# A change to a kernel

A Trainium2 kernel in raw Bass. Each change is traced through the code before it is run; then its result is given, and at the end why.

## The inputs

From the reference program:

~~~python
kernel_name = 'mk_flamingo_gated_d2_seqx_r8_1cd242'
~~~

The reference program's inputs, by name, type and shape:

~~~text
x: float32 [32, 128, 128]
ctx_1024: float32 [32, 77, 128]
g_xattn: float32 [2]
g_ffn: float32 [2]
L0_xattn_wq: float32 [128, 1024]
L0_xattn_wk: float32 [128, 1024]
L0_xattn_wv: float32 [128, 1024]
L0_xattn_wo: float32 [1024, 128]
L0_xattn_bo: float32 [128]
L0_xattn_w1: float32 [128, 512]
L0_xattn_b1: float32 [512]
L0_xattn_w2: float32 [512, 128]
L0_xattn_b2: float32 [128]
L0_xattn_ln1_g: float32 [128]
L0_xattn_ln1_b: float32 [128]
L0_xattn_ln2_g: float32 [128]
L0_xattn_ln2_b: float32 [128]
L0_ffn_gate_w: float32 [64, 128]
L0_ffn_gate_bias: float32 [64]
L0_ffn_Wg: float32 [64, 88, 128]
L0_ffn_Wu: float32 [64, 88, 128]
L0_ffn_Wd: float32 [64, 128, 88]
L0_ffn_Sg: float32 [176, 128]
L0_ffn_Su: float32 [176, 128]
L0_ffn_Sd: float32 [128, 176]
L1_xattn_Wq: float32 [32, 128]
L1_xattn_bq: float32 [32]
L1_xattn_Wk: float32 [32, 128]
L1_xattn_bk: float32 [32]
L1_xattn_Wv: float32 [128, 128]
L1_xattn_bv: float32 [128]
L1_ffn_scale: float32 [128]
L1_ffn_gate_w: float32 [16, 128]
L1_ffn_gate_b: float32 [16]
L1_ffn_mlp1_w: float32 [16, 256, 128]
L1_ffn_mlp1_b: float32 [16, 256]
L1_ffn_mlp2_w: float32 [16, 128, 128]
L1_ffn_mlp2_b: float32 [16, 128]
~~~

## The kernel

This version passes the check below. Parts that the changes do not touch are left out, as marked.

~~~python
import math
from contextlib import ExitStack
import numpy as np
import concourse.bass as bass
from concourse import mybir
F32 = mybir.dt.float32
BF16 = mybir.dt.bfloat16
I32 = mybir.dt.int32
U32 = mybir.dt.uint32
ALU = mybir.AluOpType
ACT = mybir.ActivationFunctionType
AX_X = mybir.AxisListType.X
P = 128
D = 128
B = 32
NC_CTX = 77
# ... lines 17 to 24 left out
CHUNKS = 2
TC = B // CHUNKS
G = 4
GC = TC // G
# ... lines 29 to 38 left out
class Steps:
    def __init__(self, sem, eng):
        self.sem, self.eng, self.base, self.k = sem, eng, 0, 0
    def done(self, ins):
        ins.then_inc(self.sem, 1)
        self.k += 1
    def wait(self):
        self.eng.wait_ge(self.sem, self.base + self.k)
    def step(self, ins):
        self.done(ins)
        self.wait()
    def loop(self, lo, hi, body, per):
        start = self.base + self.k
        with self.eng.Fori(lo, hi) as i:
# ... lines 53 to 56 left out
def build(nc, a):
    one = lambda i: bass.ds(i, 1)
    ctx = ExitStack()
    with ctx:
        def sb(name, shape, dt=F32):
            return ctx.enter_context(nc.sbuf_tensor("sb_" + name, shape, dt))
        def sem(name):
            return ctx.enter_context(nc.semaphore(name))
        X = sb("X", [P, B, D])
# ... lines 66 to 69 left out
        RW_ = sb("RW", [P, E * D])
        WD = RW_[0:EI, :].rearrange("p (e d) -> p e d", e=E)
        CTX = RW_[0:NC_CTX, 0:B * D].rearrange("p (b d) -> p b d", b=B)
# ... lines 73 to 93 left out
        TE = sb("TE", [P, CHUNKS, 2], I32)
        TER = sb("TER", [1, CHUNKS * SLOTS], I32)
        ZT = sb("ZT", [P, G * D])
        BS = sb("BS", [P, TC, 6])
# ... lines 98 to 105 left out
        PS = ctx.enter_context(nc.psum_tensor("PS", [P, 8, 512], F32))
# ... lines 107 to 131 left out
        CG = AW[0:NC_CTX, 0:512].rearrange("p (t n) -> p t n", t=G)
        CT = AW[:, 512:512 + G * NC_CTX]
        KP = AW[0:QK, 1024:1024 + G * NC_CTX]
        VP = AW[0:NC_CTX, 1536:2048].rearrange("p (t n) -> p t n", t=G)
        QP = AW[0:QK, 2048:2560]
        ZS = AW[0:NC_CTX, 2560:3072]
        HM = [A1[:, 512 * i:512 * (i + 1)] for i in range(2)]
        SG = [A1[:, 1024 + 512 * i:1536 + 512 * i] for i in range(2)]
        XTL = A1[:, 2048:2560]
        SX = [A1[:, 3072 + 512 * i:3584 + 512 * i] for i in range(2)]
        AT = A1[:, 4096:4608]
        RED = A1[:, 6656:6656 + D]
        LB = WGU[:, :, :].rearrange("p e n -> p (e n)")
        TT, ZB = LB[:, 0:2048], LB[:, 2048:4096]
        RTF = LB[0:48, 4096:6144]
        RTB = LB[:, 6144:7168].bitcast(BF16)
        GL, GO = (LB[:, 7168 + 320 * i:7488 + 320 * i].rearrange("p (t e) -> p t e", t=TC) for i in range(2))
        GM8 = LB[:, 7808:7936].rearrange("p (t e) -> p t e", t=TC)
        GD, GSA, GSB, GSEL = (LB[:, 7936 + 256 * i:8192 + 256 * i] for i in range(4))
        R48 = LB[:, 8960:9728].rearrange("p (t j e) -> p t j e", t=TC, j=3)
        HIB = LB[:, 9728:9856].bitcast(BF16).rearrange("p (t e) -> p t e", t=TC)
        GSUM = LB[:, 9856:9856 + TC]
# ... lines 154 to 162 stand in the diff
        a_z, a_vn, a_t, a_qk, a_q, a_k, a_sq, a_n2, a_rt, a_qn, a_kn = (sem("attn_" + n) for n in (
            "z", "vn", "zT", "zT_out", "q", "k", "squares", "sums", "roots", "qn", "kn"))
        a_qt, a_qte, a_p, a_pe, a_g, a_ge, a_o, a_y = (sem("attn_" + n) for n in (
            "qT", "qT_out", "p", "p_out", "g", "g_out", "o", "y"))
        m_z, m_t, m_te, m_h, m_he, m_o, m_x = (sem("mlp_" + n) for n in (
            "z", "zT", "zT_out", "h", "gelu", "o", "x"))
        r_z, r_zc, r_t, r_te, r_l, r_le, r_gu, r_si, r_h, r_o, r_x = (sem("rt_" + n) for n in (
            "z", "z_row", "zT", "zT_out", "logit", "logit_out", "gu", "silu", "h", "o", "x"))
        t_s, t_sel, t_rank, t_pos, t_te, t_ted, t_ter, t_rw = (sem("tab_" + n) for n in (
            "sigmoid", "chosen", "ranks", "pos", "slots", "slots_dram", "slots_row", "rows"))
        p_cp, p_sc = sem("pool_copy"), [sem(f"scatter{i}") for i in range(2)]
        e_ld = [sem(f"ex_load{i}") for i in range(4)]
        e_t, e_te, e_gu, e_si, e_h, e_ht, e_hte, e_y, e_ye = (sem("ex_" + n) for n in (
            "xT", "xT_out", "gu", "silu", "h", "hT", "hT_out", "y", "y_out"))
        e_st = [sem(f"ex_store{i}") for i in range(2)]
        l_g = [sem(f"l2_gather{i}") for i in range(4)]
        l_red, l_cg, l_fin, l_out = sem("l2_reduced"), sem("l2_ctx"), sem("l2_final"), sem("l2_stored")
        l_dve = sem("l2_hot")
        l_h, l_hm, l_sg, l_sx, l_bc, l_y = (sem("l2_" + n) for n in ("h", "hmin", "glu", "weighted", "bcast", "y"))
        n_z, n_t, n_te, n_q, n_qe, n_ct, n_cte, n_kv, n_kpe, n_vpe, n_s, n_se, n_sh, n_o = (sem("l2f_" + n) for n in (
            "z", "zT", "zT_out", "q", "q_out", "ctxT", "ctxT_out", "kv", "k_out", "v_out", "scores", "tanh",
            "sigmoid", "o"))
        n_x, n_z2, n_t2, n_t2e, n_g, n_d, n_de, n_r, n_rt, n_rte, n_acce, n_f = (sem("l2r_" + n) for n in (
            "x", "z", "zT", "zT_out", "gate", "diff", "silu", "weights", "wT", "wT_out", "sum_out", "sumT"))
        block = ctx.enter_context(nc.Block())
# ... lines 188 to 190 left out
        def chunk_tiles(c):
            return c * TC, (c + 1) * TC
# ... lines 193 to 199 left out
        def layer2_act(act):
            def attention(c):
                lo, hi = c * GC, (c + 1) * GC
# ... lines 203 to 218 left out
                with act.Fori(lo, hi - 1) as g:
# ... lines 220 to 222 left out
            def route(c):
                for i in range(GC):
                    act.wait_ge(n_t2, c * GC + i + 1)
# ... lines 226 to 230 left out
                for i in range(GC):
                    act.wait_ge(n_rt, c * GC + i + 1)
                    nc.scalar.activation(RTF[:, i * 512:(i + 1) * 512], bank(i, 1, 0, 48), ACT.Copy)
                    nc.scalar.activation(RTB[0:48, i * 512:(i + 1) * 512], bank(i, 1, 0, 48), ACT.Copy).then_inc(n_rte, 1)
            def experts(c):
                lo, hi = c * GC, (c + 1) * GC
                def sums(g):
                    act.wait_ge(l_y, g * E1 + (E1 + 2))
                    nc.scalar.activation(AT, PS[:, one(g % 2 + 4), :].rearrange("p a n -> p (a n)"),
                                         ACT.Copy).then_inc(n_acce, 1)
                def group(g, first=False):
                    for e in range(E1):
                        act.wait_ge(l_hm, g * E1 + (e + 3))
                        act.wait_ge(l_sx, g * E1 + (e + 1))
                        nc.scalar.activation(SG[e % 2], HM[e % 2], ACT.Silu, scale=ALPHA).then_inc(l_sg, 1)
                        if e == 1 and not first:
                            sums(g - 1)
                group(lo, True)
                with act.Fori(lo + 1, hi) as g:
                    group(g)
                sums(hi - 1)
            act.sem_inc(l_sg, 2)
            for c in range(CHUNKS):
# ... lines 254 to 266 stand in the diff
                        ins = v.tensor_scalar(ZT[:, t * D:(t + 1) * D], X[:, g * G + t, :], mean[:, one(i)],
                                              rstd[:, one(i)], ALU.subtract, ALU.mult)
                    ins.then_inc(n_z, 1)
                def values(g):
                    dve.wait_ge(n_kv, g + 1)
                    v.tensor_tensor(VP, bank(4, 1, 0, NC_CTX).rearrange("p (t n) -> p t n", t=G),
                                    ROWS[0:NC_CTX, R_BV:R_BV + D].unsqueeze(1).to_broadcast([NC_CTX, G, D]),
                                    ALU.add).then_inc(n_vpe, 1)
                def sigmoid(g):
                    dve.wait_ge(n_se, g + 1)
                    v.tensor_scalar(ZS, ZS, 0.5, 0.5, ALU.mult, ALU.add).then_inc(n_sh, 1)
                def x(g):
                    dve.wait_ge(n_o, g + 1)
                    tiles = bass.ds(g * G, G)
                    v.scalar_tensor_tensor(X[:, tiles, :], t3(bank(6)), TG[:, 2:3], X[:, tiles, :], ALU.mult,
                                           ALU.add).then_inc(n_x, 1)
                    dve.wait_ge(n_x, g + 1)
                    bn(X, BS, ([(g - lo) * G + t for t in range(G)], [g * G + t for t in range(G)]))
                z(lo)
                values(lo)
                dve.wait_ge(n_t, lo + 1)
                z(lo + 1)
                def body(g):
                    sigmoid(g)
                    dve.wait_ge(n_t, g + 2)
                    z(g + 2)
                    x(g)
                    values(g + 1)
                S.loop(lo, hi - 2, body, 1)
                sigmoid(hi - 2)
# ... lines 297 to 314 stand in the diff
                dve.wait_ge(n_z2, hi)
                S.wait()
                xc = X[:, c * TC:(c + 1) * TC, :]
                S.step(v.tensor_tensor(xc, xc, t1.unsqueeze(2).to_broadcast(sh), ALU.mult))
                S.done(v.tensor_tensor(xc, xc, t2.unsqueeze(2).to_broadcast(sh), ALU.subtract))
                dve.wait_ge(n_g, c + 1)
                S.step(v.tensor_tensor(GL[:, :, 0:E1], t3(bank(7)[:, 0:TC * E1], TC),
                                       ROWS[:, R_GB1:R_GB1 + E1].unsqueeze(1).to_broadcast([P, TC, E1]), ALU.add))
                for t in range(TC):
                    ins = v.max(GM8[:, t, :], GL[:, t, 0:E1])
                S.step(ins)
                S.step(v.tensor_tensor(t3(GD, TC), GL[:, :, 0:E1], GM8[:, :, 0:1].to_broadcast([P, TC, E1]),
                                       ALU.subtract))
                v.tensor_scalar(GD, GD, -1.0, None, ALU.add).then_inc(n_d, 1)
                S.step(v.memset(GM8[:, :, K1:8], GONE))
                for t in range(TC):
                    ins = v.match_replace(GO[:, t, :], GM8[:, t, :], GL[:, t, :], 2 * GONE)
                S.step(ins)
                S.done(v.tensor_scalar(t3(GSEL, TC), GO[:, :, 0:E1], 2 * GONE, None, ALU.is_equal))
                dve.wait_ge(n_de, c + 1)
                S.step(v.reciprocal(GSB, GSB))
                S.step(v.tensor_tensor(GSA, GSA, GSB, ALU.mult))
                S.step(v.tensor_tensor(GSA, GSA, GSEL, ALU.mult))
# ... lines 338 to 346 left out
            def experts(c):
                lo, hi = c * GC, (c + 1) * GC
                def x(g):
                    dve.wait_ge(n_f, g + 1)
                    tiles = bass.ds(g * G, G)
                    v.scalar_tensor_tensor(X[:, tiles, :], t3(bank(7)), TG[:, 3:4], X[:, tiles, :], ALU.mult, ALU.add).then_inc(l_fin, 1)
                def group(g, first=False):
                    for e in range(E1 + 2):
                        if e < E1:
                            dve.wait_ge(l_h, g * E1 + (e + 1))
                            dve.wait_ge(l_sg, g * E1 + (e + 1))
                            v.tensor_scalar(HM[e % 2], bank(e % 2), VEC[:, V_BM1 + e:V_BM1 + e + 1], LIMIT,
                                            ALU.add, ALU.min).then_inc(l_hm, 1)
                        if e >= 2:
                            k = e - 2
                            dve.wait_ge(l_sg, g * E1 + (k + 3))
                            dve.wait_ge(l_bc, g * E1 + (k + 1))
                            dve.wait_ge(l_y, g * E1 + (k + 1))
                            v.scalar_tensor_tensor(SX[k % 2], SG[k % 2], (LIMIT + 1.0) / ALPHA, bank(2 + k % 2),
                                                   ALU.mult, ALU.mult).then_inc(l_sx, 1)
                        if e == 5 and not first:
                            x(g - 1)
                        if c + 1 < CHUNKS and e >= 6 and e % 3 == 0 and e < 18:
                            r = e // 3 - 2
                            gathered(g * 4 + (TC + r), r, (c + 1) * TC)
# ... lines 372 to 377 stand in the diff
            dve.wait_ge(ld_l, 16 * 7)
            dve.sem_inc(l_hm, 2)
            dve.sem_inc(l_sx, 2)
            for i in range(2):
                dve.wait_ge(e_st[i], 16 * (SS // 2) * CHUNKS)
            S.done(v.memset(RTB, 0.0))
            S.done(v.memset(GL[:, :, E1:E1 + 4], GONE))
            for c in range(CHUNKS):
                attention(c)
                route(c)
                experts(c)
        def layer2_pe(pe):
            mm = nc.tensor.matmul
            def attention(c):
                lo, hi = c * GC, (c + 1) * GC
                def projections(g, first=False):
                    pe.wait_ge(n_z, g + 1)
                    for t in range(G):
                        ins = nc.tensor.transpose(PS[:, 0, t * P:(t + 1) * P], ZT[:, t * D:(t + 1) * D], ID)
                    ins.then_inc(n_t, 1)
                    pe.wait_ge(l_cg, g * 16 + 16)
                    for t in range(G):
# ... lines 400 to 427 left out
                with pe.Fori(lo, hi - 1) as g:
# ... lines 429 to 433 left out
            def route(c):
                for i in range(GC):
                    pe.wait_ge(n_z2, c * GC + i + 1)
# ... lines 437 to 439 left out
                for i in range(GC):
                    pe.wait_ge(n_t2e, c * GC + i + 1)
# ... lines 442 to 445 left out
                for i in range(GC):
# ... lines 447 to 450 left out
            def experts(c):
                lo, hi = c * GC, (c + 1) * GC
# ... lines 453 to 470 left out
                            pe.wait_ge(l_sx, g * E1 + (k + 1))
                            mm(bank(2 + k % 2), HOT[:, k * P:(k + 1) * P], cols(RTB, g), start=True,
                               stop=True).then_inc(l_bc, 1)
                        if e >= 3:
                            k = e - 3
                            pe.wait_ge(l_sx, g * E1 + (k + 3))
                            mm(acc(g), W2E[:, k, :], SX[k % 2], start=False, stop=(k == E1 - 1)).then_inc(l_y, 1)
                        if e == 2 and not first:
                            sums(g - 1)
                pe.wait_ge(n_rte, hi)
                group(lo, True)
                with pe.Fori(lo + 1, hi) as g:
                    group(g)
                sums(hi - 1)
            pe.wait_ge(ld_l, 16 * 7)
            pe.wait_ge(l_dve, 1)
            pe.sem_inc(l_y, 2)
            for c in range(CHUNKS):
                attention(c)
                route(c)
                experts(c)
        @block.sync
# ... lines 493 to 504 stand in the diff
            sp.dma_start(SGW[:, :, :], a["sgu"]).then_inc(ld_r, 16)
            sp.dma_start(SDW[:, :, :], a["sd"]).then_inc(ld_r, 16)
            sp.wait_ge(cbf, 1)
            for c in range(CHUNKS):
                z = ZERO.unsqueeze(1).to_broadcast([P, SLOTS, ROW])
                sp.dma_start(xs[c].rearrange("(s p) n -> p s n", p=P), z).then_inc(zeroed, 16)
            sp.dma_start(WGU[:, :, :], a["wgu"]).then_inc(ld_wgu, 16)
            for c in range(CHUNKS):
                sp.wait_ge(t_te, c + 1)
                sp.dma_start(te_d[c].rearrange("(p k) -> p k", k=2), TE[0:SLOTS // 2, c, :]).then_inc(t_ted, 16)
                sp.wait_ge(t_ted, 16 * (c + 1))
                sp.dma_start(TER[0:1, c * SLOTS:(c + 1) * SLOTS], te_d[c:c + 1, :]).then_inc(t_ter, 16)
            sp.wait_ge(a_y, B + 1)
            sp.dma_start(WD, a["wd"]).then_inc(ld_wd, 16)
            sp.wait_ge(t_rw, CHUNKS)
            for dst, name in ((W1E, "w1e"), (W2E, "w2e"), (WQT, "wqT1"), (WKT, "wkT1"), (WVT1, "wvT1"),
                              (GW1, "gw1"), (B2S, "b2s")):
                sp.dma_start(dst, a[name]).then_inc(ld_l, 16)
            sp.dma_start(HOTF, a["hot"]).then_inc(ld_hot, 16)
            def rows_of(t, step):
                return t[bass.ds(step * (G * P), G * P), :].rearrange("(p t) n -> p t n", p=P)
            for c in range(CHUNKS):
# ... lines 527 to 540 left out
                with sp.Fori(0, SS // 4 - 1) as q:
# ... lines 542 to 548 left out
            sp.dma_start(CG[:, :, :], a["ctx"][:, 0:G, :]).then_inc(l_cg, 16)
            for c in range(CHUNKS):
                lo, hi = c * GC, (c + 1) * GC
                with sp.Fori(lo + 1, hi + 1 if hi < NGR else hi) as g:
                    sp.wait_ge(n_ct, g)
                    sp.dma_start(CG[:, :, :], a["ctx"][:, bass.ds(g * G, G), :]).then_inc(l_cg, 16)
                with sp.Fori(lo, hi) as g:
                    sp.wait_ge(l_fin, g + 1)
                    sp.dma_start(a["out"][:, bass.ds(g * G, G), :], X[:, bass.ds(g * G, G), :]).then_inc(l_out, 16)
            sp.wait_ge(l_out, 16 * NGR)
        @block.gpsimd
        def _(pool):
            def rows(c):
# ... lines 562 to 564 left out
                with pool.Fori(c * GC, (c + 1) * GC) as g:
                    pool.wait_ge(r_z, g + 1)
                    dst = XR[:, bass.ds(g * G - c * TC, G), 0:D]
                    nc.gpsimd.tensor_copy(dst, ZT[:, :].rearrange("p (t d) -> p t d", t=G)).then_inc(r_zc, 1)
            def scatter(c):
                pool.wait_ge(t_rw, c + 1)
                pool.wait_ge(r_zc, (c + 1) * GC)
                pool.wait_ge(zeroed, 16 * CHUNKS)
                lo, _ = chunk_tiles(c)
# ... lines 574 to 580 left out
            def gather(c):
                lo, hi = chunk_tiles(c)
# ... lines 583 to 593 left out
            for c in range(CHUNKS):
                rows(c)
                scatter(c)
            for c in range(CHUNKS):
                gather(c)
        @block.scalar
        def _(act):
            S = Steps(astep, act)
            act.wait_ge(ld_c, 48)
# ... lines 603 to 606 left out
            def attention(c):
                lo, hi = chunk_tiles(c)
# ... lines 609 to 619 left out
                    act.wait_ge(a_k, b + 1)
                    nc.scalar.activation(SQK[0:NC_CTX, :], bank(3, 2, 0, NC_CTX), ACT.Square).then_inc(a_sq, 1)
                def roots(b, j):
                    act.wait_ge(a_n2, b * 2 + (1 + j))
                    h = slice(j * H, (j + 1) * H)
                    nc.scalar.activation(RN[:, h], N2[:, h], ACT.Sqrt).then_inc(a_rt, 1)
                def out2(ready, done, dst, b):
                    act.wait_ge(ready, b + 1)
                    nc.scalar.activation(dst, bank(5, 2), ACT.Copy).then_inc(done, 1)
                def g_out(b, j):
                    act.wait_ge(a_g, b * 2 + (1 + j))
                    nc.scalar.activation(GB[:, 512 * j:512 * (j + 1)], bank(5 + j), ACT.Copy).then_inc(a_ge, 1)
                qk_in(lo)
                q_sq(lo)
                roots(lo, 0)
                k_sq(lo)
                roots(lo, 1)
                with act.Fori(lo, hi - 1) as b:
                    qk_in(b + 1)
                    out2(a_qt, a_qte, QT, b)
                    q_sq(b + 1)
                    out2(a_p, a_pe, PB, b)
# ... lines 642 to 649 stand in the diff
                g_out(hi - 1, 1)
            def mlp(c):
                lo, hi = c * GC, (c + 1) * GC
                def z_out(g):
                    act.wait_ge(m_t, g + 1)
                    nc.scalar.activation(XT, bank(0), ACT.Identity, bias=VEC[:, V_LN2B:V_LN2B + 1],
                                         scale=VEC[:, V_LN2G:V_LN2G + 1]).then_inc(m_te, 1)
                def gelu(g):
                    for n in range(4):
                        act.wait_ge(m_h, g * 4 + (n + 1))
                        nc.scalar.activation(HT[:, n, :], bank(1 + n), ACT.Gelu,
                                             bias=VEC[:, V_B1 + n:V_B1 + n + 1]).then_inc(m_he, 1)
                z_out(lo)
                gelu(lo)
                with act.Fori(lo, hi - 1) as g:
                    z_out(g + 1)
                    gelu(g + 1)
            def route(c):
                lo, hi = c * GC, (c + 1) * GC
                def z_out(g):
                    act.wait_ge(r_t, g + 1)
                    nc.scalar.activation(XT, bank(0), ACT.Copy).then_inc(r_te, 1)
# ... lines 672 to 677 left out
                with act.Fori(lo, hi - 1) as g:
                    z_out(g + 1)
                    silus(g + 1)
                act.wait_ge(r_le, (c + 1) * GC)
                nc.scalar.activation(RS, RS, ACT.Sigmoid).then_inc(t_s, 1)
            def experts(c):
# ... lines 684 to 708 left out
                with act.Fori(0, (SS - 8) // 4) as q:
# ... lines 710 to 713 left out
                    body(i, i % 4)
                    i += 1
                silu(SS - 1, 1)
                y_out(SS - 3, 1)
                y_out(SS - 2, 0)
                y_out(SS - 1, 1)
            for c in range(CHUNKS):
                attention(c)
                mlp(c)
                route(c)
            for c in range(CHUNKS):
                experts(c)
            layer2_act(act)
        @block.vector
        def _(dve):
            v = nc.vector
            S = Steps(dstep, dve)
            v.memset(ZERO, 0.0)
            S.done(v.memset(N2[:], 1.0))
            S.done(v.memset(ONB[:], 1.0))
            S.done(v.memset(NT[:, 3, :], 1.0))
            dve.wait_ge(ld_c, 48)
# ... lines 736 to 742 stand in the diff
                S.step(v.tensor_scalar(dst.bitcast(I32), tmp.bitcast(I32), -1, 0x5F3759DF, ALU.mult, ALU.add))
                for _ in range(3):
                    S.step(v.scalar_tensor_tensor(tmp, dst, -0.5, dst, ALU.mult, ALU.mult))
                    S.step(v.tensor_tensor(tmp, tmp, src, ALU.mult))
                    S.step(v.scalar_tensor_tensor(dst, tmp, 1.5, dst, ALU.add, ALU.mult))
            def mean_rstd(stats, mean, rstd, var, t1):
                f = lambda k: stats[:, :, k]
                S.step(v.tensor_tensor(mean, f(1), f(4), ALU.add))
                S.done(v.tensor_scalar(mean, mean, 0.5, None, ALU.mult))
                S.step(v.tensor_tensor(t1, f(1), f(4), ALU.subtract))
                S.done(v.tensor_tensor(var, f(2), f(5), ALU.add))
                S.step(v.scalar_tensor_tensor(t1, t1, 0.25, t1, ALU.mult, ALU.mult))
                S.step(v.scalar_tensor_tensor(var, var, 1.0 / D, t1, ALU.mult, ALU.add))
                S.step(v.tensor_scalar(var, var, EPS, None, ALU.add))
                rsqrt(rstd, var, t1)
            def second_norm(var, rstd, both, t1, t2):
                S.step(v.tensor_scalar(t2, var, -EPS, None, ALU.add))
                S.step(v.tensor_tensor(t2, t2, rstd, ALU.mult))
                S.step(v.tensor_tensor(t2, t2, rstd, ALU.mult))
                S.step(v.tensor_scalar(t2, t2, EPS, None, ALU.add))
                rsqrt(both, t2, t1)
                S.step(v.tensor_tensor(both, both, rstd, ALU.mult))
            def bn(src, dst, places):
                v.memset(NT[:, 2, 0:1], 0.0)
                for i, j in zip(*places):
                    ins = v.bn_stats(dst[:, i, :], src[:, j, :])
# ... lines 769 to 774 stand in the diff
                    for j in range(G):
                        v.bn_stats(BSX[:, q * G + j, :], X[:, q * G + (lo + j), :])
                        ins = v.bn_stats(BSC[k, q * G + j, :], CTX[:, q * G + (lo + j), :])
                    S.done(ins)
                S.loop(0, TC // G, four, 1)
                S.wait()
                mean_rstd(BSX, STX[:, 0, :], STX[:, 1, :], var, t1)
                second_norm(var, STX[:, 1, :], STX[:, 2, :], t1, t2)
                mean_rstd(BSC[k], STC[:, 0, :], STC[:, 1, :], STC[:, 2, :], t1[k])
            def attention(c):
                lo, hi = chunk_tiles(c)
                meanx, rstdx, bothx = (STX[:, i, :] for i in range(3))
                meanc, rstdc = (STC[:, i, :] for i in range(2))
                def z(b):
                    i = b - lo
                    v.tensor_scalar(ZT[:, 0:D], X[:, b, :], meanx[:, one(i)], bothx[:, one(i)], ALU.subtract, ALU.mult)
                    v.tensor_scalar(ZC, CTX[:, b, :], meanc[:, one(i)], rstdc[:, one(i)],
                                    ALU.subtract, ALU.mult).then_inc(a_z, 1)
                def next_z(b):
                    dve.wait_ge(a_t, b)
                    z(b)
                def residual(b):
                    i = b - lo
                    S.step(v.tensor_scalar(Y[:, b, :], X[:, b, :], meanx[:, one(i)], rstdx[:, one(i)],
                                           ALU.subtract, ALU.mult))
                    S.done(v.tensor_tensor(Y[:, b, :], Y[:, b, :], ROWS[:, R_BO:R_BO + D], ALU.add))
                def vn(b):
                    i = b - lo
                    S.step(v.tensor_scalar(VN, CTX[:, b, :], meanc[:, one(i)], rstdc[:, one(i)],
# ... lines 804 to 806 left out
                def normalise(b, j, n, squares, src, dst, done):
                    h = slice(j * H, (j + 1) * H)
# ... lines 809 to 813 left out
                    S.step(v.reciprocal(RN[0:n, h], RN[0:n, h]))
                    v.tensor_tensor(dst.rearrange("p (h d) -> p h d", h=H), src.rearrange("p (h d) -> p h d", h=H),
                                    RN[0:n, h].unsqueeze(2).to_broadcast([n, H, DH]), ALU.mult).then_inc(done, 1)
                def queries(b):
                    normalise(b, 0, P, SQQ, bank(1, 2), QN, a_qn)
                def keys(b):
                    normalise(b, 1, NC_CTX, SQK[k, :], bank(3, 2, 0, NC_CTX), KN[k, :], a_kn)
                def y(b):
                    dve.wait_ge(a_o, b + 1)
                    v.tensor_tensor(Y[:, b, :], bank(7)[:, 0:D], Y[:, b, :], ALU.add).then_inc(a_y, 1)
                    dve.wait_ge(a_y, b + 2)
                    bn(Y, BS, ([b - lo], [b]))
                z(lo)
                vn(lo)
                queries(lo)
                keys(lo)
                next_z(lo + 1)
                def body(b, last=False):
                    if not last:
                        next_z(b + 2)
                    residual(b)
                    queries(b + 1)
# ... lines 836 to 851 stand in the diff
                        ins = v.tensor_scalar(ZT[:, t * D:(t + 1) * D], Y[:, g * G + t, :], mean[:, one(i)],
                                              rstd[:, one(i)], ALU.subtract, ALU.mult)
                    ins.then_inc(m_z, 1)
                def x(g):
                    dve.wait_ge(m_o, g + 1)
                    tiles = bass.ds(g * G, G)
                    tmp = TMP.rearrange("p (t d) -> p t d", t=G)
                    S.step(v.tensor_tensor(tmp, bank(5).rearrange("p (t d) -> p t d", t=G), Y[:, tiles, :], ALU.add))
                    S.step(v.tensor_tensor(tmp, tmp, ROWS[:, R_B2:R_B2 + D].unsqueeze(1).to_broadcast([P, G, D]),
                                           ALU.add))
                    v.scalar_tensor_tensor(X[:, tiles, :], tmp, TG[:, 0:1], X[:, tiles, :], ALU.mult,
                                           ALU.add).then_inc(m_x, 1)
                    dve.wait_ge(m_x, g + 2)
                    bn(X, BS, ([(g - lo) * G + t for t in range(G)], [g * G + t for t in range(G)]))
# ... lines 866 to 872 stand in the diff
                    z(g + 2)
# ... lines 874 to 881 stand in the diff
                    for i in range(2):
# ... lines 883 to 889 stand in the diff
                        ins = v.tensor_scalar(ZT[:, t * D:(t + 1) * D], X[:, g * G + t, :], mean[:, one(i)],
                                              rstd[:, one(i)], ALU.subtract, ALU.mult)
                    ins.then_inc(r_z, 1)
                def rest(g):
                    dve.wait_ge(r_l, g + 1)
                    v.tensor_copy(RS.rearrange("p (g n) -> p g n", g=GC)[:, g - lo, :], bank(7)[:, 0:G * E],
                                  ).then_inc(r_le, 1)
                    for n in range(2):
                        dve.wait_ge(r_si, g * 2 + (n + 1))
                        v.tensor_tensor(SHH[:, n, :], SIL[:, n, :], bank(2 + 2 * n, 1, 0, EI), ALU.mult).then_inc(r_h, 1)
                    dve.wait_ge(r_o, g + 1)
# ... lines 901 to 906 stand in the diff
                    z(g + 1)
                    rest(g)
                rest(hi - 1)
                dve.wait_ge(r_zc, hi)
                tables(c)
            def tables(c):
                t3 = lambda x, n=TC: x.rearrange("p (t e) -> p t e", t=n)
                C = t3(RC)
                dve.wait_ge(t_s, c + 1)
                S.step(v.tensor_tensor(C, t3(RS), ROWS[:, R_GBIAS:R_GBIAS + E].unsqueeze(1).to_broadcast([P, TC, E]),
                                       ALU.add))
                c8 = RC.rearrange("p (n w) -> p n w", w=8)
                N = TC * NG
                hi0 = RA[:, 0:512].rearrange("p (n w) -> p n w", w=4)
                lo0 = RA[:, 512:1024].rearrange("p (n w) -> p n w", w=4)
                hi1 = RB[:, 0:256].rearrange("p (n w) -> p n w", w=2)
                lo1 = RB[:, 256:512].rearrange("p (n w) -> p n w", w=2)
                m1 = RB[:, 512:768].rearrange("p (n w) -> p n w", w=2)
                S.done(v.tensor_tensor(hi0, c8[:, :, 0:4], c8[:, :, 4:8], ALU.max))
                S.step(v.tensor_tensor(lo0, c8[:, :, 0:4], c8[:, :, 4:8], ALU.min))
                S.done(v.tensor_tensor(hi1, hi0[:, :, 0:2], hi0[:, :, 2:4], ALU.max))
                S.done(v.tensor_tensor(m1, hi0[:, :, 0:2], hi0[:, :, 2:4], ALU.min))
# ... lines 929 to 960 left out
                for t in range(1, TC):
                    S.wait()
                    S.done(v.tensor_tensor(CSB[:, t, :], CSB[:, t - 1, :], sel3[:, t - 1, :], ALU.add))
                S.wait()
# ... lines 965 to 987 left out
                S.wait()
# ... lines 989 to 1006 left out
            def gathered(b, r, lo):
                dve.wait_ge(l_g[r], (b - r) * (4 * TOPK) + 16 * TOPK)
                S.step(v.tensor_reduce(RED, GBUF[r].rearrange("p (k d) -> p d k", k=TOPK), AX_X, ALU.add))
                v.scalar_tensor_tensor(X[:, b, :], RED, TG[:, 1:2], X[:, b, :], ALU.mult, ALU.add).then_inc(l_red, 1)
                dve.wait_ge(l_red, b + 1)
                bn(X, BS, ([b - lo], [b]))
            def experts(c):
# ... lines 1014 to 1016 left out
                    dve.wait_ge(e_si, o + i + 1)
                    dve.wait_ge(e_ht, o + i + 1)
                    for t in range(G):
                        ins = v.scalar_tensor_tensor(EH[:, t, :], ESI[:, t, :], XB[r][:, t, one(e[t] + D)],
                                                     gu_bank[r % 2][:, t, EI:2 * EI], ALU.mult, ALU.mult)
                    ins.then_inc(e_h, 1)
                def hT_out(i, r):
                    dve.wait_ge(e_ht, o + i + 2)
                    v.tensor_copy(EHT[r % 2], bank(5, 1, 0, EI)).then_inc(e_hte, 1)
                h(0, 0)
                def body(i, r):
                    hT_out(i, r)
                    h(i + 1, (r + 1) % 4)
                done = 0
                if c:
                    done = GC * 8
                    start = (c - 1) * TC
                    def steps8(q):
                        for r in range(8):
                            body(q * 8 + r, r % 4)
                            if r % 2:
                                gathered(q * 4 + (start + r // 2), r // 2, start)
                    S.loop(0, GC, steps8, 8)
# ... lines 1040 to 1045 stand in the diff
            attention_stats(0)
            for c in range(CHUNKS):
                attention(c)
                mlp(c)
                route(c)
            dve.sem_inc(e_h, 1)
# ... lines 1052 to 1058 stand in the diff
            pe.wait_ge(ld_c, 48)
            pe.wait_ge(ld_w, 64)
            for i in range(4):
                for j in range(4):
                    h = 4 * i + j
                    ins = mm(PS[:, 1 + i, j * D:(j + 1) * D], WVT[:, h, :], WO[:, h, :], start=True, stop=True)
                ins.then_inc(wh_mm, 1)
            pe.wait_ge(wh_ok, 4)
            def attention(c):
                lo, hi = chunk_tiles(c)
                def T(b):
                    pe.wait_ge(a_z, b + 1)
                    nc.tensor.transpose(PS[:, 0, 0:P], ZT[:, 0:D], ID)
                    nc.tensor.transpose(PS[:, 0, P:P + NC_CTX], ZC, ID[0:NC_CTX, 0:NC_CTX]).then_inc(a_t, 1)
                def q(b):
                    pe.wait_ge(a_qk, b + 1)
                    for j in range(2):
                        ins = mm(PS[:, 1 + j, :], QNT, WQ[:, 512 * j:512 * (j + 1)], start=True, stop=True)
                    ins.then_inc(a_q, 1)
                def k(b):
                    for j in range(2):
                        ins = mm(PS[0:NC_CTX, 3 + j, :], KNT, WK[:, 512 * j:512 * (j + 1)], start=True, stop=True)
                    ins.then_inc(a_k, 1)
# ... lines 1082 to 1112 left out
                with pe.Fori(lo, hi - 1) as b:
# ... lines 1114 to 1129 left out
            def mlp(c):
                lo, hi = c * GC, (c + 1) * GC
# ... lines 1132 to 1143 left out
                transposes(m_z, m_t, lo)
                up(lo)
                with pe.Fori(lo, hi - 1) as g:
                    transposes(m_z, m_t, g + 1)
# ... lines 1148 to 1150 left out
            def route(c):
                lo, hi = c * GC, (c + 1) * GC
# ... lines 1153 to 1168 left out
                transposes(r_z, r_t, lo)
                rest(lo)
                with pe.Fori(lo, hi - 1) as g:
                    transposes(r_z, r_t, g + 1)
# ... lines 1173 to 1182 left out
            def experts(c):
# ... lines 1184 to 1223 left out
                with pe.Fori(0, (SS - 8) // 4) as q:
# ... lines 1225 to 1236 left out
            for c in range(CHUNKS):
# ... lines 1238 to 1240 left out
                if c == 0:
                    pe.wait_ge(ld_m, 32)
                mlp(c)
                if c == 0:
                    pe.wait_ge(ld_r, 48)
                route(c)
            pe.wait_ge(t_ter, 16 * CHUNKS)
            pe.wait_ge(ld_wgu, 16)
            pe.wait_ge(ld_wd, 16)
            pe.sem_inc(e_ht, 1)
            for c in range(CHUNKS):
# ... lines 1252 to 1254 left out
def kernel(**inputs):
# ... lines 1256 to 1276 left out
    arrays = {
        "x": t(i["x"].transpose(1, 0, 2)),
        "ctx": t(i["ctx_1024"].transpose(1, 0, 2)),
# ... lines 1280 to 1315 left out
~~~

## The check

Each version is built for the chip and then run in the instruction-level simulator with its race detector on. The run must end, and the outputs must be finite and agree with the reference within bounds. A version can fail by a data race, a semaphore race, a deadlock, NaN or inf, wrong values, a read of memory that it has not written, or a refusal by the build. The simulator fills memory that was never written with NaN and refuses most reads of bytes that still belong to an earlier tile. The race detector takes semaphore waits and drains, with what follows from them, as order. Queue order serves between TensorE's matmuls and transposes, except in the row-tile case below; on another engine it does not order a compute instruction's write after an earlier compute instruction's read, whatever the distance. It also counts as data races, when nothing orders them, two engines on one PSUM bank and 32-partition quadrant, reads included; two matmuls from different row tiles of one tiling mode into one bank and quadrant; and two Pool instructions in which different Q7 cores both read or both write the same 16 partitions, the cores being counted from each operand's start partition. A wait on an engine's compute instruction covers its earlier compute instructions. Most reads of SBUF or PSUM bytes last written under another tensor's name are refused, padding included.

## Change 1, to the kernel above

~~~diff
--- before.py
+++ after.py
@@ -154,9 +154,10 @@
         xs = [nc.dram_tensor(f"sorted_rows{c}", [SLOTS * P, ROW], F32).ap() for c in range(CHUNKS)]
         ys = [nc.dram_tensor(f"sorted_out{c}", [SLOTS * P, D], F32).ap() for c in range(CHUNKS)]
         te_d = nc.dram_tensor("slot_experts", [CHUNKS, SLOTS], I32).ap()
-        ld_c, ld_x, ld_w, ld_m, ld_r, ld_wgu, ld_wd, ld_l, ld_hot = (sem(n) for n in (
-            "ld_const", "ld_tokens", "ld_attn", "ld_mlp", "ld_route", "ld_wgu", "ld_wd", "ld_layer2", "ld_hot"))
+        ld_c, ld_w, ld_m, ld_r, ld_wgu, ld_wd, ld_l, ld_hot = (sem(n) for n in (
+            "ld_const", "ld_attn", "ld_mlp", "ld_route", "ld_wgu", "ld_wd", "ld_layer2", "ld_hot"))
         zeroed = sem("zeroed")
+        ld_x = [sem(f"ld_tokens{i}") for i in range(CHUNKS)]
         dstep, astep = sem("dve_step"), sem("act_step")
         gates, wh_mm, wh_ok = sem("gates"), sem("wh_mm"), sem("wh_ok")
         cbf = sem("const_bf16")
@@ -254,13 +255,12 @@
                 attention(c)
                 route(c)
                 experts(c)
-        def layer2_dve(dve, S, bn, mean_rstd, second_norm, gathered):
+        def layer2_dve(dve, S, bn, tile_stats, gathered):
             v = nc.vector
             mean, rstd, var, both, t1, t2 = (ST[:, i, :] for i in range(6))
             sh = [P, TC, D]
             def attention(c):
                 lo, hi = c * GC, (c + 1) * GC
-                mean_rstd(BS, mean, rstd, var, t1)
                 def z(g):
                     for t in range(G):
                         i = (g - lo) * G + t
@@ -297,18 +297,21 @@
                 x(hi - 2)
                 values(hi - 1)
                 sigmoid(hi - 1)
+                dve.wait_ge(n_z, hi)
+                tile_stats(slice(0, TC - G), True)
                 x(hi - 1)
-                S.wait()
             def route(c):
                 lo, hi = c * GC, (c + 1) * GC
-                mean_rstd(BS, mean, rstd, var, t1)
-                second_norm(var, rstd, both, t1, t2)
-                with dve.Fori(lo, hi) as g:
+                def z(g):
                     for t in range(G):
                         i = (g - lo) * G + t
                         ins = v.tensor_scalar(t3(ZB, TC)[:, i, :], X[:, g * G + t, :], mean[:, one(i)],
                                               both[:, one(i)], ALU.subtract, ALU.mult)
                     ins.then_inc(n_z2, 1)
+                with dve.Fori(lo, hi - 1) as g:
+                    z(g)
+                tile_stats(slice(TC - G, TC), True)
+                z(hi - 1)
                 S.step(v.tensor_scalar(t1, rstd, TG[:, 3:4], None, ALU.mult))
                 S.step(v.tensor_tensor(t2, t1, mean, ALU.mult))
                 S.done(v.tensor_scalar(t1, t1, 1.0, None, ALU.add))
@@ -372,6 +375,8 @@
                 gathers = 2 * G if c + 1 < CHUNKS else 0
                 group(lo, True)
                 S.loop(lo + 1, hi, group, gathers)
+                if gathers:
+                    tile_stats(slice(0, TC))
                 x(hi - 1)
             dve.wait_ge(ld_hot, 16)
             v.tensor_copy(HOT, HOTF).then_inc(l_dve, 1)
@@ -493,12 +498,16 @@
         def _(sp):
             for dst, name in ((CON, "con"), (VEC, "vec"), (ROWS, "rows")):
                 sp.dma_start(dst[:], a[name]).then_inc(ld_c, 16)
-            sp.dma_start(X[:, :, :], a["x"]).then_inc(ld_x, 16)
-            sp.dma_start(CTX, a["ctx"]).then_inc(ld_x, 16)
+            sp.dma_start(X[:, 0:TC, :], a["x"][:, 0:TC, :]).then_inc(ld_x[0], 16)
+            sp.dma_start(CTX[:, 0:TC, :], a["ctx"][:, 0:TC, :]).then_inc(ld_x[0], 16)
             sp.dma_start(WVT, a["wvT"]).then_inc(ld_w, 16)
             sp.dma_start(WO, a["wo"]).then_inc(ld_w, 16)
             sp.dma_start(WQ, a["wq"]).then_inc(ld_w, 16)
             sp.dma_start(WK, a["wk"]).then_inc(ld_w, 16)
+            for c in range(1, CHUNKS):
+                lo, hi = chunk_tiles(c)
+                sp.dma_start(X[:, lo:hi, :], a["x"][:, lo:hi, :]).then_inc(ld_x[c], 16)
+                sp.dma_start(CTX[:, lo:hi, :], a["ctx"][:, lo:hi, :]).then_inc(ld_x[c], 16)
             sp.dma_start(W1[:], a["w1"]).then_inc(ld_m, 16)
             sp.dma_start(W2[:], a["w2"]).then_inc(ld_m, 16)
             sp.dma_start(GWT[:], a["gwT"]).then_inc(ld_r, 16)
@@ -642,8 +651,8 @@
                     roots(b + 1, 0)
                     k_sq(b + 1)
                     g_out(b, 0)
+                    g_out(b, 1)
                     roots(b + 1, 1)
-                    g_out(b, 1)
                 out2(a_qt, a_qte, QT, hi - 1)
                 out2(a_p, a_pe, PB, hi - 1)
                 g_out(hi - 1, 0)
@@ -736,7 +745,7 @@
             v.tensor_copy(UPB[:], CON[:, C_UP:C_UP + P]).then_inc(cbf, 1)
             dve.sem_inc(a_y, 1)
             dve.sem_inc(m_x, 1)
-            dve.wait_ge(ld_x, 32)
+            dve.wait_ge(ld_x[0], 32)
             dve.wait_ge(gates, 1)
             def rsqrt(dst, src, tmp):
                 S.step(v.tensor_scalar(tmp.bitcast(I32), src.bitcast(I32), 1, None, ALU.logical_shift_right))
@@ -769,6 +778,12 @@
                 S.done(ins)
             mean, rstd, var, both, t1, t2 = (ST[:, i, :] for i in range(6))
             k = slice(0, NC_CTX)
+            def tile_stats(tiles, rms=False):
+                x = (v[:, tiles] for v in (mean, rstd, var, t1))
+                S.wait()
+                mean_rstd(BS[:, tiles, :], *x)
+                if rms:
+                    second_norm(*(v[:, tiles] for v in (var, rstd, both, t1, t2)))
             def attention_stats(c):
                 lo, _ = chunk_tiles(c)
                 def four(q):
@@ -836,16 +851,17 @@
                     dve.wait_ge(a_p, b + 1)
                     vn(b + 1)
                     keys(b + 1)
+                    if last:
+                        residual(b + 1)
+                        if c:
+                            dve.wait_ge(r_z, c * GC)
+                        tile_stats(slice(0, TC - 2))
                     y(b)
                 S.loop(lo, hi - 2, body, 9)
                 body(hi - 2, True)
-                residual(hi - 1)
-                S.wait()
                 y(hi - 1)
-                S.wait()
             def mlp(c):
                 lo, hi = c * GC, (c + 1) * GC
-                mean_rstd(BS, mean, rstd, var, t1)
                 def z(g):
                     for t in range(G):
                         i = (g - lo) * G + t
@@ -866,7 +882,9 @@
                 z(lo)
                 dve.wait_ge(m_t, lo + 1)
                 z(lo + 1)
+                tile_stats(slice(TC - 2, TC))
                 if c + 1 < CHUNKS:
+                    dve.wait_ge(ld_x[c + 1], 32)
                     attention_stats(c + 1)
                 def body(g):
                     dve.wait_ge(m_t, g + 2)
@@ -874,8 +892,9 @@
                     x(g)
                 S.loop(lo, hi - 2, body, 3)
                 x(hi - 2)
+                dve.wait_ge(m_z, hi)
+                tile_stats(slice(0, TC - G))
                 x(hi - 1)
-                S.wait()
             def route(c):
                 lo, hi = c * GC, (c + 1) * GC
                 if c:
@@ -883,7 +902,6 @@
                         dve.wait_ge(p_sc[i], 16 * TOPK * (TC // 2) * c)
                 else:
                     dve.wait_ge(zeroed, 16 * CHUNKS)
-                mean_rstd(BS, mean, rstd, var, t1)
                 def z(g):
                     for t in range(G):
                         i = (g - lo) * G + t
@@ -901,6 +919,7 @@
                     v.scalar_tensor_tensor(X[:, bass.ds(g * G, G), :], bank(5).rearrange("p (t d) -> p t d", t=G),
                                            TG[:, 1:2], X[:, bass.ds(g * G, G), :], ALU.mult, ALU.add).then_inc(r_x, 1)
                 z(lo)
+                tile_stats(slice(TC - G, TC))
                 with dve.Fori(lo, hi - 1) as g:
                     dve.wait_ge(r_t, g + 1)
                     dve.wait_ge(r_zc, g + 1)
@@ -1040,6 +1059,8 @@
                 with dve.Fori(done // 4, SS // 4 - 1) as q:
                     for r in range(4):
                         body(q * 4 + r, r)
+                if c:
+                    tile_stats(slice(0, TC))
                 for i in range(SS - 4, SS - 1):
                     body(i, i % 4)
                 hT_out(SS - 1, 3)
@@ -1052,7 +1073,7 @@
             dve.wait_ge(t_ter, 16 * CHUNKS)
             for c in range(CHUNKS):
                 experts(c)
-            layer2_dve(dve, S, bn, mean_rstd, second_norm, gathered)
+            layer2_dve(dve, S, bn, tile_stats, gathered)
         @block.tensor
         def _(pe):
             mm = nc.tensor.matmul
~~~

### Trace

1. The hunks in order.
 - `ld_x` becomes a list of CHUNKS = 2 semaphores.
 - `layer2_dve` takes `tile_stats`; its attention loses the opening `mean_rstd`.
 - Layer 2 attention's tail computes stats for tiles 0..11 before the last `x`. Route computes 12..15 after three groups of z. An `S.wait()` goes.
 - Layer 2 experts gain `tile_stats(0:16)` when gathers ran.
 - The X and CTX loads are split by chunk.
 - ACT moves `g_out(b, 1)` ahead of `roots(b + 1, 1)`.
 - DVE waits `ld_x[0]`, and gains the helper `tile_stats` over ST and BS.
 - Layer 1 attention moves `residual(hi-1)` and adds stats 0..13. MLP adds stats 14..15, a wait on `ld_x[1]`, then stats 0..11. Route adds stats 12..15. Expert chunk 1 adds stats 0..15.

2. Loads. `ld_x[0]` and `ld_x[1]` each receive two DMAs of 16, so 32 is reached only when both have landed. The Trainium skill's DMA page says that only the full count shows that all data landed; 32 is the full count of both. DVE waits `ld_x[0]` before `attention_stats(0)`, which reads tiles 0..15. Who first reads tiles 16..31? `attention_stats(1)` in `mlp(0)`, directly after `dve.wait_ge(ld_x[c + 1], 32)`. Attention of chunk 1 follows on the same engine. Chunk 0's `x` and route write X tiles 0..15 only, disjoint from the later DMA. WD overwrites RW after `a_y` reaches B+1, which is after all the CTX reads. `chunk_tiles` is defined before the sync block.

3. The helper. `for v in (...)` inside a generator does not rebind the outer `v`. `S.wait()` opens it; `mean_rstd` ends with stepped instructions, so its results are complete on return, `mean` included. The operands are SBUF slices in fp32 with matching widths (12, 14, 2, 4 or 16). The bitcasts to I32 keep 4 bytes.

4. Layer 1 attention, chunk 0, lo = 0, hi = 16. The loop runs b = 0..13, so `y(13)` has put BS slot 13. `body(14, True)` does residual(14), queries(15), vn(15), keys(15), residual(15), then stats 0..13: slots 0..13 are all written. `S.wait()` covers their `bn_stats`, if `bn` ends in the `S.done(ins)` seen as context in the diff. `y(14)` and `y(15)` write slots 14 and 15, which are not read by it. Does `y(15)` read Y[15] before residual(15) completes? The opening `S.wait()` of `tile_stats` lies between them. The loop's 9 counts are unchanged, since the new code stands under `last`.

5. Overwriting ST for chunk 1: earlier readers are `route(0)` z calls. `dve.wait_ge(r_z, c * GC)` with 4 covers all four groups. The earlier reads of var and t1 are stepped.

6. MLP, lo = 0, hi = 4. z(0) reads columns 0..3 and z(1) reads 4..7, all from stats 0..13. Then stats 14..15 wait for `y(15)`'s bn. z(2) and z(3) follow in the body, after that, so columns 8..15 are ready. `attention_stats(1)` writes var, t1, t2 and STX, and leaves mean and rstd of ST. Its overwriting of STX and STC follows attention's `a_o` wait for the last tile. After `x(2)`, slots 0..11 hold the new stats. `dve.wait_ge(m_z, hi)` asks for 4, and z(0), z(1), z(2), z(3) have all been issued, so it cannot hang and it closes the overwrite of mean and rstd. `x(3)` then writes slots 12..15. The loop's per count is 3 and its body is untouched.

7. Route: z(0) reads columns 0..3; X tiles 0..3 were awaited through `m_x`. Stats 12..15 begin with `S.wait()`, covering `x(3)`'s bn. The columns being overwritten were last read by MLP z(3), covered by `m_z`. z(3) comes in the loop's last trip, later. For chunk 1 the same holds with hi = 8.

8. Experts, chunk 1. `steps8` calls `gathered` four times per trip over 4 trips, tiles 0..15; 2 counts each give the loop's 8. Then stats 0..15. Earlier readers of mean are route(1) z; `dve.wait_ge(r_zc, hi)` closes them, Pool having waited `r_z`. `tile_stats` waits on nothing but DVE, so PE and ACT only wait longer.

9. Layer 2 attention, chunk 0: z(0) reads finished stats. z(0), z(1), then the loop's z(2), z(3): `n_z` reaches 4, satisfying the new wait. `x(2)` has written slots 8..11. Stats 0..11 overwrite mean, rstd and both; the z readers are covered by `n_z`, and the previous chunk's readers of `both` by `n_z2`. Route's loop g = 0..2 reads columns 0..11; X of those groups was awaited on `n_x`. `tile_stats(12:16, True)` opens with `S.wait()`, which replaces the removed one and covers `x(3)`'s bn. z(3) follows, then `t1` is written after all stepped uses. `dve.wait_ge(n_z2, hi)` stands before X is altered.

10. Layer 2 experts, chunk 0: e = 6, 9, 12, 15 gives r = 0..3, so each of 4 groups gathers tiles 16+4g+r, and all 16 BS slots are written before the stats. Mean, t1 and t2 were last read in route under stepped instructions; the done `subtract` with t2 is covered by later waits. Chunk 1 has no gathers and needs no stats. `x(hi - 1)` does not use ST.

11. ACT order. `roots(b+1, 1)` now stands behind `a_g` of 2b+2. Could that wait need `keys(b+1)`, which needs these roots? DVE reaches `keys(b+1)` after `a_p` of b+1, meaning p(b) is finished; `out2(a_p, a_pe, PB, b)` precedes both in ACT. g(b) then consumes PB of tile b. PE's loop lines 1114 to 1129 are left out, so its order between g(b) and the use of KN(b+1) cannot be read; no printed line makes g(b, 1) depend on tile b+1's keys. GB's halves and RN are distinct buffers, and each move keeps its own wait.

12. The forecast is a pass. The riskiest new accesses are the partial overwrites of mean and rstd, closed by `dve.wait_ge(m_z, hi)`, `dve.wait_ge(n_z, hi)` and `dve.wait_ge(r_z, c * GC)`. The remaining doubt is PE's hidden order for the moved `g_out`, which would show as a deadlock.

Verdict before the run: it passes the check (chance of passing: 85 in 100).

### Result

The version passed the check.

## Why change 1 passed

A near version failed with a semaphore race:

~~~text
SemaphoreRace: DVE (I-2991) waits for semaphore $101 ld_tokens >= 32, which can be met by SP (I-55) (incremented it to 16), SP (I-56) (incremented it to 32) and also by SP (I-61) (incremented it to 48), SP (I-62) (incremented it to 64): on hardware the wait may pass after either.
~~~

From that version to this one:

~~~diff
--- before.py
+++ after.py
@@ -155,7 +155,8 @@
         ys = [nc.dram_tensor(f"sorted_out{c}", [SLOTS * P, D], F32).ap() for c in range(CHUNKS)]
         te_d = nc.dram_tensor("slot_experts", [CHUNKS, SLOTS], I32).ap()
-        ld_c, ld_x, ld_w, ld_m, ld_r, ld_wgu, ld_wd, ld_l, ld_hot = (sem(n) for n in (
-            "ld_const", "ld_tokens", "ld_attn", "ld_mlp", "ld_route", "ld_wgu", "ld_wd", "ld_layer2", "ld_hot"))
+        ld_c, ld_w, ld_m, ld_r, ld_wgu, ld_wd, ld_l, ld_hot = (sem(n) for n in (
+            "ld_const", "ld_attn", "ld_mlp", "ld_route", "ld_wgu", "ld_wd", "ld_layer2", "ld_hot"))
         zeroed = sem("zeroed")
+        ld_x = [sem(f"ld_tokens{i}") for i in range(CHUNKS)]
         dstep, astep = sem("dve_step"), sem("act_step")
         gates, wh_mm, wh_ok = sem("gates"), sem("wh_mm"), sem("wh_ok")
@@ -498,6 +499,6 @@
             for dst, name in ((CON, "con"), (VEC, "vec"), (ROWS, "rows")):
                 sp.dma_start(dst[:], a[name]).then_inc(ld_c, 16)
-            sp.dma_start(X[:, 0:TC, :], a["x"][:, 0:TC, :]).then_inc(ld_x, 16)
-            sp.dma_start(CTX[:, 0:TC, :], a["ctx"][:, 0:TC, :]).then_inc(ld_x, 16)
+            sp.dma_start(X[:, 0:TC, :], a["x"][:, 0:TC, :]).then_inc(ld_x[0], 16)
+            sp.dma_start(CTX[:, 0:TC, :], a["ctx"][:, 0:TC, :]).then_inc(ld_x[0], 16)
             sp.dma_start(WVT, a["wvT"]).then_inc(ld_w, 16)
             sp.dma_start(WO, a["wo"]).then_inc(ld_w, 16)
@@ -506,6 +507,6 @@
             for c in range(1, CHUNKS):
                 lo, hi = chunk_tiles(c)
-                sp.dma_start(X[:, lo:hi, :], a["x"][:, lo:hi, :]).then_inc(ld_x, 16)
-                sp.dma_start(CTX[:, lo:hi, :], a["ctx"][:, lo:hi, :]).then_inc(ld_x, 16)
+                sp.dma_start(X[:, lo:hi, :], a["x"][:, lo:hi, :]).then_inc(ld_x[c], 16)
+                sp.dma_start(CTX[:, lo:hi, :], a["ctx"][:, lo:hi, :]).then_inc(ld_x[c], 16)
             sp.dma_start(W1[:], a["w1"]).then_inc(ld_m, 16)
             sp.dma_start(W2[:], a["w2"]).then_inc(ld_m, 16)
@@ -745,5 +746,5 @@
             dve.sem_inc(a_y, 1)
             dve.sem_inc(m_x, 1)
-            dve.wait_ge(ld_x, 32)
+            dve.wait_ge(ld_x[0], 32)
             dve.wait_ge(gates, 1)
             def rsqrt(dst, src, tmp):
@@ -884,5 +885,5 @@
                 tile_stats(slice(TC - 2, TC))
                 if c + 1 < CHUNKS:
-                    dve.wait_ge(ld_x, 32 * (c + 2))
+                    dve.wait_ge(ld_x[c + 1], 32)
                     attention_stats(c + 1)
                 def body(g):
~~~

The easiest place to break was the split load. X and CTX now arrive in four DMAs instead of two, and DVE starts on tiles 0..15 while the loads for 16..31 may still be in flight. `dve.wait_ge(ld_x[0], 32)` is sound because only two increments of 16 reach `ld_x[0]`. `dve.wait_ge(ld_x[c + 1], 32)` guards the second pair in the same way before `attention_stats(1)`.

The near version had one `ld_x` for all four DMAs. Its `dve.wait_ge(ld_x, 32)` is the wait in the message, since the other DVE wait on `ld_x` that the diff shows, `32 * (c + 2)`, asks for 64: I-55 and I-56 raise the count to 16 and 32, I-61 and I-62 to 48 and 64, and the wait "may pass after either". No wait separated the pairs. The Trainium skill's DMA page states the same hazard: two DMAs in flight on one semaphore can fill a count before the first has fully landed. Before the change, one `ld_x` was enough, since only two DMAs raised it and 32 was its total.

The other new risk is overwriting `mean` and `rstd` under pending z reads. `dve.wait_ge(m_z, hi)`, `dve.wait_ge(n_z, hi)` and `dve.wait_ge(r_z, c * GC)` hold it, and the `S.wait()` opening `tile_stats` covers the last `bn_stats`. Removing those waits was not run.

On a chip. No chip run of this version is shown, and a pass in the simulator leaves that open.

The trace in hindsight. The forecast was right. Step 2 decided it: each `ld_x[c]` receives exactly two DMAs, so 32 is reached only when both have landed. Steps 4 to 10 closed the partial-statistics overwrites with the printed waits. Step 11 rested on left-out lines of the tensor engine's loop for the moved `g_out(b, 1)`; the pass settles that this order does not deadlock in the simulator.

To carry over. When one load is split into DMAs awaited at different points, check that no later DMA can raise the semaphore of an earlier wait while both are in flight: recount which DMAs increment each semaphore, and where a wait asks for less than that total, check that each increment it does not count is ordered after the wait or after the increments it counts.
